# A change to a kernel

A Trainium2 kernel in raw Bass. Each change is traced through the code before it is run; then its result is given, and at the end why.

## The inputs

From the reference program:

~~~python
kernel_name = 'mk_decoder_preln_d1_seqx_r4_21a4c3'
~~~

The reference program's inputs, by name, type and shape:

~~~text
x: float32 [16, 256, 512]
ctx_2048: float32 [16, 256, 512]
L0_attn_Wqkv: float32 [1536, 512]
L0_attn_bqkv: float32 [1536]
L0_attn_Wo: float32 [512, 512]
L0_attn_bo: float32 [512]
L0_xattn_ssm_kernel: float32 [32, 512]
L0_xattn_D: float32 [32]
L0_ffn_gate_w: float32 [8, 512]
L0_ffn_w1: float32 [8, 512, 2048]
L0_ffn_b1: float32 [8, 2048]
L0_ffn_w2: float32 [8, 2048, 512]
L0_ffn_b2: float32 [8, 512]
~~~

## The kernel

This version passes the check below. Parts that the changes do not touch are left out, as marked.

~~~python
from contextlib import ExitStack
import concourse.bass as bass
from concourse import mybir
F32 = mybir.dt.float32
F32R = mybir.dt.float32r
BF16 = mybir.dt.bfloat16
I32 = mybir.dt.int32
U32 = mybir.dt.uint32
ALU = mybir.AluOpType
ACT = mybir.ActivationFunctionType
AX = mybir.AxisListType
P = 128
B, T, C = 16, 256, 512
KT = C // P
# ... lines 15 to 21 left out
def view(ap, offset, dims):
    return bass.AP(tensor=ap.tensor, offset=ap.offset + offset, ap=[list(ap.ap[0])] + [list(d) for d in dims])
def ge(eng, sem, count):
    if isinstance(count, int) and count <= 0:
        return
    eng.wait_ge(sem, count)
# ... lines 28 to 50 left out
TAPW = C + P
KX = CI * B + 64
PAIR = 576
HALVES = ((0, 320), (320, 576))
POOL_LOW = 2
# ... lines 56 to 59 left out
        self.k, self.parity = k, parity
# ... lines 61 to 71 left out
def attention(nc, x, Wqkv, bqkv, Wo, bo, cos_t, sin_t, ssm_kernel, ssm_D, x_mid, taps_d):
    with ExitStack() as ctx:
        def sb(name, shape, dt=F32):
            return ctx.enter_context(nc.sbuf_tensor(name, shape, dt))
        def sem(name):
            return ctx.enter_context(nc.semaphore(name))
        w_stage = sb("w_stage", [P, 4, C])
        y_rows, x_res = w_stage[:, 0:NT, :], w_stage[:, NT:2 * NT, :]
        wT_hi, wT_lo = sb("wT_hi", [P, KT, 3 * C], F32R), sb("wT_lo", [P, KT, 3 * C], F32R)
        woT_hi, woT_lo = sb("woT_hi", [P, KT, C], F32R), sb("woT_lo", [P, KT, C], F32R)
        bias_qk, bias_v, bo_rows = sb("bias_qk", [P, 8]), sb("bias_v", [P, KT]), sb("bo_rows", [P, C])
# ... lines 83 to 85 left out
        x_in = sb("x_in", [P, NT, C])
# ... lines 87 to 103 left out
        const_loaded, x_loaded, res_loaded = sem("const_loaded"), sem("x_loaded"), sem("res_loaded")
# ... lines 105 to 107 left out
        zeroed, const_built = sem("zeroed"), sem("const_built")
# ... lines 109 to 126 left out
        taps = q_rot[0:CH, :, :, :].rearrange("p a b c -> p (a b c)")[:, 0:C]
        taps_backwards = view(taps, C - 1, [[-1, C]])
# ... lines 129 to 137 left out
        def _(sp):
# ... lines 139 to 151 left out
            def body(b0, b1, b2, b3):
                if b3:
                    row3 = sp.snap(b3.n)
                    ge(sp, x_mid_stored, b3.n * 32)
                    sp.dma_start(x_res, x[row3].rearrange("(t p) c -> p t c", p=P)).then_inc(res_loaded, 16)
# ... lines 157 to 177 left out
        def _(pool):
            pool.memset(taps_hi[:, C:TAPW].bitcast(F32), 0.0).then_inc(taps_zeroed, 1)
            pool.memset(taps_lo[:, C:TAPW].bitcast(F32), 0.0).then_inc(taps_zeroed, 1)
            pool.memset(ident[:], 0.0).then_inc(zeroed, 1)
            pool.memset(mask_b[:], 0.0).then_inc(zeroed, 1)
            pool.wait_ge(zeroed, 2)
            pool.affine_select(out=ident[:], in_=ident[:], compare_op=ALU.not_equal, fill=1.0, base=0,
                               pattern=[[-1, P]], channel_multiplier=1).then_inc(zeroed, 1)
            pool.affine_select(out=mask_b[:], in_=mask_b[:], compare_op=ALU.is_ge, fill=MASKED, base=0,
                               pattern=[[-1, P]], channel_multiplier=1).then_inc(const_built, 1)
            pool.wait_ge(zeroed, 3)
            pool.tensor_copy(ident_b[:], ident[:]).then_inc(const_built, 1)
# ... lines 190 to 196 left out
            pool.tensor_copy(taps_hi[:, 0:C], taps_backwards).then_inc(taps_built, 1)
            pool.wait_ge(taps_built, 2)
            pool.tensor_tensor(taps_lo[:, 0:C], taps_backwards, taps_hi[:, 0:C].bitcast(F32), ALU.subtract).then_inc(taps_built, 1)
# ... lines 200 to 207 left out
            def body(b0, b1, b2, b3):
                for s in range(12):
                    if s == 3 and b3:
                        pool.wait_ge(res_loaded, b3.n * 16 + 16)
                        bo_both = view(bo_rows[:], 0, [[0, NT], [1, C]])
# ... lines 213 to 229 left out
        def _(act):
# ... lines 231 to 233 left out
            for k in range(KT):
                src = bqkv[2 * C + k * P:2 * C + (k + 1) * P].rearrange("(p o) -> p o", o=1)
# ... lines 236 to 319 left out
        def _(dve):
            def norm_stats(b):
                dve.wait_ge(x_loaded, b.n * 16 + 16)
                for t in range(NT):
                    dve.bn_stats(stats[:, t, :], x_in[:, t, :]).then_inc(stats_chain, 1)
                for t in range(NT):
                    wait_apart(dve, stats_chain, b.n * 6 + (t + 1), dve_passed)
                    dve.bn_aggr(mean_var[:, t, :], stats[:, t, :]).then_inc(stats_chain, 1)
                dve.wait_ge(stats_chain, b.n * 6 + 4)
                dve.tensor_scalar(var_eps[:], mean_var[:, :, 1], EPS, None, ALU.add).then_inc(stats_chain, 1)
                dve.wait_ge(stats_chain, b.n * 6 + 5)
                dve.tensor_scalar(newt[:].bitcast(I32), var_eps[:].bitcast(I32), 1, None,
                                  ALU.logical_shift_right).then_inc(stats_chain, 1)
                dve.wait_ge(stats_chain, b.n * 6 + 6)
                dve.tensor_scalar(rstd[:].bitcast(I32), newt[:].bitcast(I32), -1.0, MAGIC,
                                  ALU.mult, ALU.add).then_inc(guess_done, 1)
            def norm_apply(b):
                dve.wait_ge(newton_done, b.n * NEWTON + NEWTON)
                for t in range(NT):
                    dve.tensor_scalar(x_in[:, t, :], x_in[:, t, :], mean_var[:, t, 0:1], rstd[:, t:t + 1],
                                      ALU.subtract, ALU.mult).then_inc(xn_done, 1)
            norm_stats(Batch(0, 0))
            for w in range(16):
# ... lines 343 to 345 left out
                dve.tensor_tensor(lo, src, hi.bitcast(F32), ALU.subtract).then_inc(w_lo_done, 1)
                if w == 2:
                    norm_apply(Batch(0, 0))
# ... lines 349 to 358 left out
            def p_low(b, u):
                dve.wait_ge(p_hi_done, b.n * 12 + (u + 1))
                ge(dve, pv_done, b.n * 12 + (u - 1))
                dve.tensor_tensor(p_lo[:, u % 2, :], t_bank[u % 2][:], p_hi[:, u % 2, :].bitcast(F32),
                                  ALU.subtract).then_inc(p_lo_done, 1)
# ... lines 364 to 372 left out
            def body(b0, b1, b2, b3):
                for s in range(12):
# ... lines 375 to 385 left out
                    if s in ROTATED and b1:
                        i = ROTATED.index(s)
                        dve.wait_ge(r_hi_done, b1.n * 4 + (i + 1))
                        dve.tensor_tensor(r_lo[:, i % 2, :], q_rot[:, i % 2].rearrange("p m t -> p (m t)"),
                                          r_hi[:, i % 2, :].bitcast(F32), ALU.subtract).then_inc(r_lo_done, 1)
                    if s in (1, 2) and b1:
                        dve.wait_ge(xt_hi_done, b1.n * 2 + s)
                        cols = slice((s - 1) * P, s * P)
                        dve.tensor_tensor(xT_lo[:, :, cols], bank[:].rearrange("p (k t) -> p k t", k=KT),
                                          xT_hi[:, :, cols].bitcast(F32), ALU.subtract).then_inc(xt_lo_done, 1)
# ... lines 396 to 405 left out
                    if s in (5, 7) and b3:
                        t = (s - 5) // 2
                        dve.wait_ge(yt_hi_done, b3.n * 2 + (t + 1))
                        for k in range(KT):
                            cols = slice(t * P, (t + 1) * P)
                            ins = dve.scalar_tensor_tensor(out=yT_lo[:, k, cols], in0=bank[:, k * P:(k + 1) * P],
                                                           scalar=bias_v[:, k:k + 1], in1=yT_hi[:, k, cols].bitcast(F32),
                                                           op0=ALU.add, op1=ALU.subtract)
                        ins.then_inc(yt_lo_done, 1)
                    if s in (3, 10) and b1:
# ... lines 416 to 418 left out
                        dve.tensor_tensor(vs[:, t, :, 1, :], bank[:].rearrange("p (h d) -> p h d", d=HD),
                                          vs[:, t, :, 0, :].bitcast(F32), ALU.subtract).then_inc(v_lo_done, 1)
                    if s == 3 and b0:
                        norm_stats(b0)
                    if s == 7 and b0:
                        norm_apply(b0)
# ... lines 425 to 432 left out
        def _(pe):
# ... lines 434 to 437 left out
            pe.wait_ge(zeroed, 3)
# ... lines 439 to 446 left out
            pe.wait_ge(const_built, 2)
# ... lines 448 to 503 left out
            def general(s, b1, b3):
# ... lines 505 to 513 left out
                if s in (2, 9) and b1:
# ... lines 515 to 520 left out
                    project_rows((xT_hi, xT_lo), (wT_hi, wT_lo), slice(t * P, (t + 1) * P), slice(2 * C, 3 * C), bank, v_done)
# ... lines 522 to 536 left out
                        pe.wait_ge(qk_out, b1.n * 4 + 1)
                    if not b1:
                        pe.wait_ge(x_mid_done, b3.n * 2)
                        pe.wait_ge(v_lo_done, 2 * B)
                        pe.wait_ge(yt_lo_done, b3.n * 2)
                    pe.wait_ge(y_done, b3.n * 4 + 4)
                    for k in range(KT):
                        ins = pe.transpose(bank[:, k * P:(k + 1) * P], y_rows[:, t, k * P:(k + 1) * P], ident[:])
                    ins.then_inc(yt_done, 1)
                if s in (10, 11) and b3:
                    t = s - 10
                    pe.wait_ge(yt_lo_done, b3.n * 2 + (t + 1))
                    if b1:
                        pe.wait_ge(qk_out, b1.n * 4 + (t + 3))
                    else:
                        pe.wait_ge(x_mid_done, b3.n * 2)
                    project_rows((yT_hi, yT_lo), (woT_hi, woT_lo), slice(t * P, (t + 1) * P), slice(0, C), bank, wo_done)
            def body(b0, b1, b2, b3):
                for s in range(12):
                    if b2:
                        scores(b2, s)
                    if s == 0 and b3:
                        turn_probs(b3, 11)
                    if s >= 1 and b2:
                        turn_probs(b2, s - 1)
                    general(s, b1, b3)
                    if s <= 1 and b3:
                        values(b3, s + 10)
                    if s >= 2 and b2:
                        values(b2, s - 2)
            schedule(pe, body)
def weight_dst(w_qkv, w_o, psum, w):
    if w < 8:
        dst = w_qkv[:, :, w * P:(w + 1) * P].rearrange("p k (d r) -> p k r d", r=GH)
        return dst, psum[w % 8][:].rearrange("p (k r d) -> p k r d", k=KT, r=GH)
    dst = w_qkv[:, :, w * P:(w + 1) * P] if w < 12 else w_o[:, :, (w - 12) * P:(w - 11) * P]
    return dst, psum[w % 8][:].rearrange("p (k o) -> p k o", k=KT)
def rotary_tables():
    import numpy as np
    half = HD // 2
    p = np.arange(half, dtype=np.float32)
    theta = np.power(np.float32(10000.0), -np.power(np.float32(2.0), p) / np.float32(HD)).astype(np.float32)
    angle = np.arange(1, T + 1, dtype=np.float32)[:, None] * theta
    freq = (np.arange(P) // GH) % half
    sign = np.where(np.arange(P) < P // 2, 1.0, -1.0).astype(np.float32)[:, None]
    return np.cos(angle).T[freq].copy(), np.sin(angle).T[freq] * sign
def backwards(rows):
    return view(rows, P - 1, [[P, KT], [-1, P]])
class Head:
    def __init__(self, k, parity):
        self.k, self.parity = k, parity
        self.n = k * 2 + parity
class Step:
    def __init__(self, k, parity):
        self.k, self.parity = k, parity
        self.n = k * 2 + parity
    def head(self, d):
        if isinstance(self.n, int) and not 0 <= self.n + d < CH:
            return None
        return Head(self.k + (self.parity + d) // 2, (self.parity + d) % 2)
def conv_schedule(body):
    def run(eng):
        for n in range(-3, 4):
            body(Step(n // 2, n % 2))
        with eng.Fori(2, 14) as i:
            body(Step(i, 0))
            body(Step(i, 1))
        for n in range(28, 35):
            body(Step(n // 2, n % 2))
    return run
def split_product(pe, out, lhs, rhs, first, last):
    pe.matmul(out, lhs[0], rhs[0], start=first, stop=False)
    pe.matmul(out, lhs[0], rhs[1], start=False, stop=False)
    return pe.matmul(out, lhs[1], rhs[0], start=False, stop=last)
def convolution(nc, x_mid, ctx_in, taps_d, gate_w, logits, x_out, zT_d):
    with ExitStack() as ctx:
        def sb(name, shape, dt=F32):
            return ctx.enter_context(nc.sbuf_tensor(name, shape, dt))
        def sem(name):
            return ctx.enter_context(nc.semaphore(name))
# ... lines 617 to 623 stand in the diff
        kT = sb("kT", [P, KT, KX])
        qT = [sb(f"qT{i}", [P, KT, KX]) for i in range(2)]
        pairs = [sb(f"pairs{i}", [P, KT, PAIR]) for i in range(2)]
        kv_hi, kv_lo = ([sb(f"kv_{w}{i}", [P, KT, PAIR], F32R) for i in range(2)] for w in ("hi", "lo"))
        terms = [sb(f"terms{i}", [P, KT, TERM]) for i in range(2)]
        acc = sb("acc", [P, KT, P])
        zT_hi, zT_lo = sb("zT_hi", [P, KT, P], F32R), sb("zT_lo", [P, KT, P], F32R)
        stats, mean_var = sb("conv_stats", [P, 2, 6]), sb("conv_mean_var", [P, 2, 2])
        var_eps, rstd, newt = sb("conv_var_eps", [P, 2]), sb("conv_rstd", [P, 2]), sb("conv_newt", [P, 2])
        minus_mean, shift = sb("minus_mean", [P, 2]), sb("shift", [P, 2])
        half_var, three_halves = sb("half_var", [P, 2]), sb("three_halves", [P, 1])
        psum = [ctx.enter_context(nc.psum_tensor(f"conv_bank{i}", [P, 512], F32)) for i in range(8)]
        y_bank = (psum[0:2], psum[2:4])
        kT_bank, qT_bank, out_bank, z_bank = psum[4:8]
        logit_bank = z_bank
        names = ("zeroed", "terms_zeroed", "const_built", "gate_loaded", "gate_turned", "gate_split", "ctx_loaded", "mid_loaded", "res_loaded",
                 "ctx_turned", "kT_out", "mid_normed", "mid_turned", "qT_out", "pairs_done", "kv_hi_done", "kv_lo0_done", "kv_lo_done",
                 "conv_done", "terms_done", "half_summed", "acc_done", "acc_turned", "out_done", "out_normed",
                 "z_turned", "z_hi_done", "z_lo_done", "logits_done", "logits_out", "out_stored", "z_stored",
                 "norm_cleared", "stats0_chain", "stats1_chain", "guess_chain", "guess_done", "newton_done", "shift_done",
                 "dve_passed", "pool_passed")
        S = {nm: sem("conv_" + nm) for nm in names}
        taps_loaded = [sem(f"conv_taps_loaded{i}") for i in range(2)]
        stats_chain = [S["stats0_chain"], S["stats1_chain"]]
        mid_v = x_mid.rearrange("s b c -> (s b) c")
        block = ctx.enter_context(nc.Block())
        @block.sync
        def _(sp):
            sp.dma_start(gate_rows[:], gate_w).then_inc(S["gate_loaded"], 16)
            def body(step):
                early, front, split, tail, out = (step.head(d) for d in (3, 2, 1, -1, -2))
                if tail:
                    h = sp.snap(tail.n)
                    ge(sp, S["out_done"], tail.n)
                    sp.dma_start(res_rows[:], mid_v[bass.ds(h * P, P), :]).then_inc(S["res_loaded"], 16)
                if split:
                    h = sp.snap(split.n)
                    ge(sp, S["conv_done"], split.n * 4 - 4)
                    for w, dst in ((0, taps_hi), (1, taps_lo)):
                        band = taps_d[w, h, :]
                        band = bass.AP(tensor=band.tensor, offset=band.offset, ap=[[1, P], [1, C]])
                        sp.dma_start(dst[split.parity][:].bitcast(F32), band).then_inc(taps_loaded[split.parity], 16)
                if early:
                    h = sp.snap(early.n)
                    ge(sp, S["ctx_turned"], early.n)
                    src = ctx_in[:, bass.ds(h * CI, CI), :].rearrange("b i c -> i b c")
# ... lines 670 to 677 stand in the diff
                    sp.dma_start(x_out[h], out_rows[:]).then_inc(S["out_stored"], 16)
                if out:
                    h = sp.snap(out.n)
                    sp.wait_ge(S["z_lo_done"], out.n + 1)
                    sp.dma_start(zT_d[0, h], zT_hi[:].bitcast(F32)).then_inc(S["z_stored"], 16)
                    sp.dma_start(zT_d[1, h], zT_lo[:].bitcast(F32)).then_inc(S["z_stored"], 16)
            conv_schedule(body)(sp)
            sp.wait_ge(S["out_stored"], 16 * CH)
            sp.wait_ge(S["z_stored"], 32 * CH)
        @block.gpsimd
        def _(pool):
            pool.memset(ident[:], 0.0).then_inc(S["zeroed"], 1)
            pool.wait_ge(S["zeroed"], 1)
            pool.affine_select(out=ident[:], in_=ident[:], compare_op=ALU.not_equal, fill=1.0, base=0,
# ... lines 692 to 702 stand in the diff
                    for j, (a, b) in enumerate(((5, 4), (7, 6), (5, 8), (5, 7))):
                        if j >= 2:
# ... lines 705 to 710 stand in the diff
                    ge(pool, S["kv_lo_done"], front.n - 1)
                    k, p = kT[:], pairs[front.parity][:]
                    row = [KX, KT]
                    pool.tensor_tensor(view(p, 0, [[PAIR, KT], [P, 2], [1, P]]), view(k, 0, [row, [0, 2], [1, P]]),
                                       view(k, 0, [row, [B, 2], [1, P]]), ALU.mult).then_inc(S["pairs_done"], 1)
                    pool.tensor_tensor(view(p, 320, [[PAIR, KT], [P, 2], [1, P]]), view(k, 0, [row, [0, 2], [1, P]]),
                                       view(k, 2 * B, [row, [B, 2], [1, P]]), ALU.mult).then_inc(S["pairs_done"], 1)
                    pool.tensor_tensor(view(p, 256, [[PAIR, KT], [1, 64]]), view(k, 0, [row, [1, 64]]),
                                       view(k, 64, [row, [1, 64]]), ALU.mult).then_inc(S["pairs_done"], 1)
            conv_schedule(body)(pool)
        @block.scalar
        def _(act):
            def newton(step):
                done, base = S["newton_done"], (step.n + 1) * NEWTON15
                act.wait_ge(S["guess_done"], step.n + 2)
                act.activation(newt[:], rstd[:], ACT.Square).then_inc(done, 1)
                for i in range(3):
                    act.wait_ge(done, base + 5 * i + 1)
                    for w in range(2):
                        act.activation(newt[:, w:w + 1], newt[:, w:w + 1], ACT.Identity, bias=three_halves[:],
                                       scale=half_var[:, w:w + 1]).then_inc(done, 1)
                    act.wait_ge(done, base + 5 * i + 3)
                    for w in range(2):
                        act.activation(rstd[:, w:w + 1], rstd[:, w:w + 1], ACT.Identity, scale=newt[:, w:w + 1]).then_inc(done, 1)
                    act.wait_ge(done, base + 5 * i + 5)
                    if i < 2:
                        act.activation(newt[:], rstd[:], ACT.Square).then_inc(done, 1)
                for w in range(2):
                    ins = act.activation(shift[:, w:w + 1], minus_mean[:, w:w + 1], ACT.Identity, scale=rstd[:, w:w + 1])
                ins.then_inc(S["shift_done"], 1)
            def norm_apply(step, w, out, rows, done):
                act.wait_ge(S["shift_done"], step.n + 2)
                act.activation(out, rows, ACT.Identity, bias=shift[:, w:w + 1], scale=rstd[:, w:w + 1]).then_inc(done, 1)
            def body(step):
                front, split, out, last = (step.head(d) for d in (2, 1, -2, -3))
                if split:
                    act.wait_ge(S["pairs_done"], split.n * 3 + 3)
                    ge(act, S["conv_done"], split.n * 4 - 4)
                    act.activation(kv_hi[split.parity][:], pairs[split.parity][:], ACT.Copy).then_inc(S["kv_hi_done"], 1)
                if front:
                    act.wait_ge(S["ctx_turned"], front.n + 1)
                    ge(act, S["pairs_done"], front.n * 3)
                    src = kT_bank[:].rearrange("p (k t) -> p k t", k=KT)
                    act.activation(kT[:, :, 0:P], src, ACT.Copy).then_inc(S["kT_out"], 1)
                    act.activation(kT[:, :, P:KX], src[:, :, 0:64], ACT.Copy).then_inc(S["kT_out"], 1)
                if split or out:
                    newton(step)
                if last:
                    at = last.n if isinstance(last.n, int) else act.snap(last.n)
                    act.wait_ge(S["logits_done"], last.n + 1)
                    act.activation(logits[:, bass.ds(at * CI, CI)], logit_bank[:, 0:CI], ACT.Copy).then_inc(S["logits_out"], 1)
                if out:
                    ge(act, S["z_turned"], out.n)
# ... lines 764 to 770 stand in the diff
                    ge(act, S["logits_done"], out.n)
                    act.activation(zT_hi[:], z_bank[:].rearrange("p (k t) -> p k t", k=KT), ACT.Copy).then_inc(S["z_hi_done"], 1)
                if split:
                    act.wait_ge(S["mid_turned"], split.n + 1)
                    ge(act, S["terms_done"], split.n * 4 - 4)
                    src = qT_bank[:].rearrange("p (k t) -> p k t", k=KT)
                    q = qT[split.parity]
                    act.activation(q[:, :, 0:P], src, ACT.Copy).then_inc(S["qT_out"], 1)
                    act.activation(q[:, :, P:KX], src[:, :, 0:64], ACT.Copy).then_inc(S["qT_out"], 1)
            conv_schedule(body)(act)
        @block.vector
        def _(dve):
            for t in terms:
                dve.memset(view(t[:], P, [[TERM, KT], [P + B, 4], [1, B]]), 0.0).then_inc(S["terms_zeroed"], 1)
                dve.memset(view(t[:], 8 * P + 64, [[TERM, KT], [1, 64]]), 0.0).then_inc(S["terms_zeroed"], 1)
            dve.wait_ge(S["gate_turned"], 1)
            src = z_bank[:, 0:KT * CI].rearrange("p (k e) -> p k e", k=KT)
            dve.tensor_copy(gateT_hi[:], src).then_inc(S["gate_split"], 1)
            dve.wait_ge(S["gate_split"], 1)
            dve.tensor_tensor(gateT_lo[:], src, gateT_hi[:].bitcast(F32), ALU.subtract).then_inc(S["gate_split"], 1)
            dve.memset(mean_var[:], 0.0).then_inc(S["norm_cleared"], 1)
            dve.memset(three_halves[:], 1.5).then_inc(S["norm_cleared"], 1)
            dve.wait_ge(S["norm_cleared"], 2)
            dve.wait_ge(S["terms_zeroed"], 4)
            def norm_stats(h, w, rows):
                dve.bn_stats(stats[:, w, :], rows).then_inc(stats_chain[w], 1)
            def norm_mean_var(h, w):
                wait_apart(dve, stats_chain[w], h.n * 2 + 1, S["dve_passed"])
                dve.bn_aggr(mean_var[:, w, :], stats[:, w, :]).then_inc(stats_chain[w], 1)
            def guess(step, n):
                chain, base = S["guess_chain"], step.n * 4 + 8
                front, split, tail, out = (step.head(d) for d in (2, 1, -1, -2))
                if n == 0:
                    if split:
                        dve.wait_ge(S["mid_normed"], split.n + 1)
                    if out:
                        dve.wait_ge(S["out_normed"], out.n + 1)
                    if front:
                        dve.wait_ge(stats_chain[0], front.n * 2 + 2)
                    if tail:
                        dve.wait_ge(stats_chain[1], tail.n * 2 + 2)
                    dve.tensor_scalar(var_eps[:], mean_var[:, :, 1], EPS, None, ALU.add).then_inc(chain, 1)
                    dve.tensor_scalar(minus_mean[:], mean_var[:, :, 0], -1.0, None, ALU.mult).then_inc(chain, 1)
                    dve.tensor_scalar(half_var[:], mean_var[:, :, 1], EPS, -0.5, ALU.add, ALU.mult).then_inc(chain, 1)
                elif n == 1:
                    dve.wait_ge(chain, base + 3)
                    dve.tensor_scalar(newt[:].bitcast(I32), var_eps[:].bitcast(I32), 1, None,
                                      ALU.logical_shift_right).then_inc(chain, 1)
                else:
                    dve.wait_ge(chain, base + 4)
                    dve.tensor_scalar(rstd[:].bitcast(I32), newt[:].bitcast(I32), -1.0, MAGIC,
                                      ALU.mult, ALU.add).then_inc(S["guess_done"], 1)
            def products(h, lb):
                ya, yb = y_bank[lb % 2]
                q, t = qT[h.parity][:, lb, :], terms[h.parity][:, lb, :]
                a, b = ya[:], yb[:]
                if lb == 0:
                    dve.wait_ge(S["qT_out"], h.n * 2 + 2)
                    ge(dve, S["acc_turned"], h.n - 1)
                dve.wait_ge(S["conv_done"], h.n * 4 + (lb + 1))
                two = [[P, 2], [1, P]]
                for out, y, m in (
                    (view(t, 0, [[P + B, 2], [1, P]]), view(a, 0, two), view(q, 0, [[0, 2], [1, P]])),
                    (view(t, 2 * (P + B), [[P + B, 2], [1, P]]), view(b, 0, two), view(q, 0, [[0, 2], [1, P]])),
                    (view(t, 5 * P, [[1, P]]), view(a, P, [[1, P]]), view(q, B, [[1, P]])),
                    (view(t, 6 * P, two), view(b, 0, two), view(q, 2 * B, [[B, 2], [1, P]])),
                    (view(t, 4 * P + 64, [[4 * P - 64, 2], [1, 64]]), view(a, 2 * P, [[0, 2], [1, 64]]), view(q, 0, [[64, 2], [1, 64]])),
                ):
                    ins = dve.tensor_tensor(out, y, m, ALU.mult)
                ins.then_inc(S["terms_done"], 1)
            def body(step):
                front, split, conv, tail, out = (step.head(d) for d in (2, 1, 0, -1, -2))
                if conv:
                    products(conv, 1)
                if tail:
                    dve.wait_ge(S["terms_done"], tail.n * 4 + 4)
                    ge(dve, S["acc_turned"], tail.n)
                    rows = view(terms[tail.parity][:], 0, [[TERM, KT], [1, P], [P, 4]])
                    dve.tensor_reduce(acc[:], rows, AX.X, ALU.add).then_inc(S["acc_done"], 1)
                if conv:
                    products(conv, 2)
                if split:
                    dve.wait_ge(S["kv_hi_done"], split.n + 1)
                    dve.tensor_tensor(kv_lo[split.parity][:, POOL_LOW:KT], pairs[split.parity][:, POOL_LOW:KT],
                                      kv_hi[split.parity][:, POOL_LOW:KT].bitcast(F32),
                                      ALU.subtract).then_inc(S["kv_lo_done"], 1)
                if conv:
# ... lines 858 to 864 stand in the diff
                    ge(dve, S["out_stored"], tail.n * 16)
                    ge(dve, S["out_normed"], tail.n)
                    rows, res = (t[:].rearrange("p (k c) -> p k c", k=KT) for t in (out_rows, res_rows))
                    dve.tensor_tensor(rows, backwards(out_bank[:]), res, ALU.add).then_inc(S["out_done"], 1)
                if front:
                    norm_mean_var(front, 0)
                if tail:
                    dve.wait_ge(S["out_done"], tail.n + 1)
                    norm_stats(tail, 1, out_rows[:])
                if out:
                    dve.wait_ge(S["z_hi_done"], out.n + 1)
                    dve.tensor_tensor(zT_lo[:], z_bank[:].rearrange("p (k t) -> p k t", k=KT), zT_hi[:].bitcast(F32),
                                      ALU.subtract).then_inc(S["z_lo_done"], 1)
                if tail:
                    norm_mean_var(tail, 1)
                if split:
                    products(split, 0)
                if front or tail:
                    guess(step, 0)
                if front or tail:
                    guess(step, 1)
                    guess(step, 2)
            conv_schedule(body)(dve)
        @block.tensor
        def _(pe):
            pe.wait_ge(S["gate_loaded"], 16)
            pe.wait_ge(S["const_built"], 1)
            for k in range(KT):
                ins = pe.transpose(z_bank[:, k * CI:(k + 1) * CI], gate_rows[:, k * P:(k + 1) * P], ident[0:CI, 0:CI])
            ins.then_inc(S["gate_turned"], 1)
            def turn(bank, rows, done):
                for k in range(KT):
                    ins = pe.transpose(bank[:, k * P:(k + 1) * P], rows[:, k * P:(k + 1) * P], ident[:])
                ins.then_inc(done, 1)
            def convolve(h, lb):
                if lb == 0:
                    pe.wait_ge(S["kv_lo0_done"], h.n + 1)
                    pe.wait_ge(S["kv_lo_done"], h.n + 1)
                    pe.wait_ge(taps_loaded[h.parity], h.k * 32 + 32)
                ge(pe, S["terms_done"], h.n * 4 + (lb - 1))
                for mb in range(lb + 1):
                    r = slice(C - (lb - mb + 1) * P, C - (lb - mb) * P)
                    hi, lo = taps_hi[h.parity][:, r], taps_lo[h.parity][:, r]
                    for bank, (c0, c1) in zip(y_bank[lb % 2], HALVES):
                        ins = split_product(pe, bank[:, 0:c1 - c0], (hi, lo),
                                            (kv_hi[h.parity][:, mb, c0:c1], kv_lo[h.parity][:, mb, c0:c1]),
                                            mb == 0, mb == lb)
                ins.then_inc(S["conv_done"], 1)
            def body(step):
                front, split, conv, tail, out, last = (step.head(d) for d in (2, 1, 0, -1, -2, -3))
                if conv:
                    convolve(conv, 1)
                if front:
                    pe.wait_ge(S["ctx_loaded"], front.n * 16 + 16)
                    ge(pe, S["kT_out"], front.n * 2)
                    turn(kT_bank, ctx_rows, S["ctx_turned"])
                if last:
                    pe.wait_ge(S["z_lo_done"], last.n + 1)
                    for k in range(KT):
                        ins = split_product(pe, logit_bank[:, 0:CI], (zT_hi[:, k, :], zT_lo[:, k, :]),
                                            (gateT_hi[:, k, :], gateT_lo[:, k, :]), k == 0, k == KT - 1)
                    ins.then_inc(S["logits_done"], 1)
                if conv:
                    convolve(conv, 2)
                if conv:
                    convolve(conv, 3)
                if tail:
                    pe.wait_ge(S["half_summed"], tail.n * 4 + 4)
                    pe.wait_ge(S["acc_done"], tail.n + 1)
                    ge(pe, S["out_done"], tail.n)
                    for k in range(KT):
                        t = terms[tail.parity][:, k]
                        for n, rows in enumerate((t[:, 5 * P:6 * P], acc[:, k])):
                            ins = pe.matmul(out_bank[:, k * P:(k + 1) * P], rows, ident[:], start=(n == 0), stop=(n == 1))
                    ins.then_inc(S["acc_turned"], 1)
                if out:
                    if isinstance(out.n, int) and out.n == 0:
                        pe.wait_ge(S["gate_split"], 2)
                    pe.wait_ge(S["out_normed"], out.n + 1)
                    ge(pe, S["logits_out"], out.n)
                    turn(z_bank, z_rows, S["z_turned"])
                if split:
                    pe.wait_ge(S["mid_normed"], split.n + 1)
                    ge(pe, S["qT_out"], split.n * 2)
                    turn(qT_bank, q_rows, S["mid_turned"])
                if split:
                    convolve(split, 0)
# ... lines 952 to 957 left out
def experts(nc, logits, x_d, zT_d, w1, b1, w2, b2, out):
    with ExitStack() as ctx:
        def sb(name, shape, dt=F32):
            return ctx.enter_context(nc.sbuf_tensor(name, shape, dt))
        def sem(name):
            return ctx.enter_context(nc.semaphore("moe_" + name))
        w1_hi, w1_lo = sb("w1_hi", [P, FT, KT, P], F32R), sb("w1_lo", [P, FT, KT, P], F32R)
        w2_hi, w2_lo = sb("w2_hi", [P, FT, C], F32R), sb("w2_lo", [P, FT, C], F32R)
        w1_stage, w2_stage = sb("w1_stage", [P, 2, KT, P]), sb("w2_stage", [P, 2, C])
# ... lines 967 to 969 left out
        x_rows = [sb(f"x_rows{i}", [P, TB, C]) for i in range(2)]
        b1_rows, b1_cols, b2_rows = sb("b1_rows", [FT, 2, P]), sb("b1_cols", [P, 2, FT]), sb("b2_rows", [P, 2, C])
# ... lines 972 to 980 left out
        const_built, routed, total_done, exp_done = sem("const_built"), sem("routed"), sem("total_done"), sem("exp_done")
# ... lines 982 to 1001 left out
        def _(sp):
            def load(e, k, parity):
# ... lines 1004 to 1008 left out
                for w, dst in ((0, z_hi), (1, z_lo)):
                    src = zT_d[w, bass.ds(blk, TB)].rearrange("t p k c -> p t (k c)")
                    sp.dma_start(dst[parity][:].rearrange("p t k c -> p t (k c)").bitcast(F32), src).then_inc(z_loaded[parity], 16)
                ge(sp, x_stored[parity], k * 16 if e == 0 else k * 16 * TB + (64 - 4 * 16 * TB))
                sp.dma_start(x_rows[parity][:], x_d[bass.ds(blk, TB)].rearrange("t p c -> p t c")).then_inc(x_loaded[parity], 16)
            def store(e, it, parity):
                at = it if isinstance(it, int) else sp.snap(it)
                if e == 0:
# ... lines 1017 to 1019 left out
                    sp.dma_start(x_d[bass.ds(blk, TB)].rearrange("t p c -> p t c"), x_rows[parity][:]).then_inc(x_stored[parity], 16)
                    return
                for t in range(TB):
# ... lines 1023 to 1025 left out
                    dst = out[:, bass.ds(pos, CI), :].rearrange("b i c -> i b c")
# ... lines 1027 to 1061 left out
        def _(pool):
            pool.memset(ident[:], 0.0).then_inc(const_built, 1)
            pool.wait_ge(const_built, 1)
            pool.affine_select(out=ident[:], in_=ident[:], compare_op=ALU.not_equal, fill=1.0, base=0,
                               pattern=[[-1, FT]], channel_multiplier=1).then_inc(const_built, 1)
# ... lines 1067 to 1075 left out
            for j in range(FT):
# ... lines 1077 to 1081 left out
                pool.tensor_tensor(w1_lo[:, j], w1_stage[:, j % 2], w1_hi[:, j].bitcast(F32), ALU.subtract).then_inc(w_high1, 1)
                pool.wait_ge(w_high1, 3 * j + 3)
                pool.tensor_tensor(w2_lo[:, j], w2_stage[:, j % 2], w2_hi[:, j].bitcast(F32), ALU.subtract).then_inc(w_ready, 1)
# ... lines 1085 to 1112 left out
        def _(dve):
# ... lines 1114 to 1140 left out
            dve.tensor_tensor(own[:], own[:], view(inv[:], 0, [[0, 2], [1, CH]]), ALU.subtract).then_inc(routed, 1)
# ... lines 1142 to 1150 left out
            def low_weights(j):
                for n, (hi, lo, stage) in enumerate(((w1_hi, w1_lo, w1_stage), (w2_hi, w2_lo, w2_stage))):
                    dve.wait_ge(w_high0, 2 * j + n + 1)
                    ins = dve.tensor_tensor(lo[:, j], stage[:, j % 2], hi[:, j].bitcast(F32), ALU.subtract)
# ... lines 1155 to 1158 left out
            def body(e, k, parity):
                it = k * 2 + parity
                for j in range(FT):
# ... lines 1162 to 1165 left out
                    dve.tensor_tensor(h_lo[:, j % 2, :], hid[:, j % 2, :], h_hi[:, j % 2, :].bitcast(F32),
                                      ALU.subtract).then_inc(h_low, 1)
                    if j == 3:
                        at = dve.snap(it * TB)
                        dve.tensor_copy(share_now[:], share[:].rearrange("p n t -> p (n t)")[:, bass.ds(at, TB)]).then_inc(share_out, 1)
# ... lines 1171 to 1186 left out
        def _(pe):
            pe.sem_inc(y_part, 2)
            pe.wait_ge(const_built, 2)
# ... lines 1190 to 1230 left out
def decoder_layer(nc, a, out):
    x_mid = nc.dram_tensor("x_mid", (T, B, C), F32, kind="Internal").ap()
    taps_d = nc.dram_tensor("taps_d", (2, CH, TAPW), F32, kind="Internal").ap()
    x_d = nc.dram_tensor("x_d", (CH, P, C), F32, kind="Internal").ap()
# ... lines 1235 to 1239 left out
def kernel(**inputs):
# ... lines 1241 to 1246 left out
    given.update(cos=cos_t, sin=sin_t)
# ... lines 1248 to 1251 left out
    out = nc.dram_tensor("out_0", (B, T, C), F32, kind="ExternalOutput").ap()
    decoder_layer(nc, args, out)
    return run(nc, [arrays], core_ids=[0]).results[0]["out_0"]
~~~

## The check

Each version is built for the chip and then run in the instruction-level simulator with its race detector on. The run must end, and the outputs must be finite and agree with the reference within bounds. A version can fail by a data race, a semaphore race, a deadlock, NaN or inf, wrong values, a read of memory that it has not written, or a refusal by the build. The simulator fills memory that was never written with NaN and refuses most reads of bytes that still belong to an earlier tile. The race detector takes semaphore waits and drains, with what follows from them, as order. Queue order serves between TensorE's matmuls and transposes, except in the row-tile case below; on another engine it does not order a compute instruction's write after an earlier compute instruction's read, whatever the distance. It also counts as data races, when nothing orders them, two engines on one PSUM bank and 32-partition quadrant, reads included; two matmuls from different row tiles of one tiling mode into one bank and quadrant; and two Pool instructions in which different Q7 cores both read or both write the same 16 partitions, the cores being counted from each operand's start partition. A wait on an engine's compute instruction covers its earlier compute instructions. Most reads of SBUF or PSUM bytes last written under another tensor's name are refused, padding included.

## Change 1, to the kernel above

~~~diff
--- before.py
+++ after.py
@@ -617,7 +617,8 @@
         ident = sb("conv_ident", [P, P])
         gate_rows = sb("gate_rows", [CI, C])
         gateT_hi, gateT_lo = sb("gateT_hi", [P, KT, CI], F32R), sb("gateT_lo", [P, KT, CI], F32R)
-        ctx_rows, mid_rows, res_rows = sb("ctx_rows", [P, C]), sb("mid_rows", [P, C]), sb("res_rows", [P, C])
+        ctx_rows, res_rows = sb("ctx_rows", [P, C]), sb("res_rows", [P, C])
+        mid_rows = [sb(f"mid_rows{i}", [P, C]) for i in range(2)]
         q_rows = sb("q_rows", [P, C])
         out_rows, z_rows = sb("out_rows", [P, C]), sb("z_rows", [P, C])
         taps_hi, taps_lo = ([sb(f"taps_{w}{i}", [P, C], F32R) for i in range(2)] for w in ("hi", "lo"))
@@ -670,8 +671,8 @@
                     sp.dma_start(ctx_rows[:], src).then_inc(S["ctx_loaded"], 16)
                 if front:
                     h = sp.snap(front.n)
-                    ge(sp, S["mid_normed"], front.n)
-                    sp.dma_start(mid_rows[:], mid_v[bass.ds(h * P, P), :]).then_inc(S["mid_loaded"], 16)
+                    ge(sp, S["mid_normed"], front.n - 1)
+                    sp.dma_start(mid_rows[front.parity][:], mid_v[bass.ds(h * P, P), :]).then_inc(S["mid_loaded"], 16)
                 if tail:
                     h = sp.snap(tail.n)
                     sp.wait_ge(S["out_done"], tail.n + 1)
@@ -692,11 +693,6 @@
                                pattern=[[-1, P]], channel_multiplier=1).then_inc(S["const_built"], 1)
             def body(step):
                 front, split, tail = (step.head(d) for d in (2, 1, -1))
-                if split:
-                    pool.wait_ge(S["kv_hi_done"], split.n + 1)
-                    pool.tensor_tensor(kv_lo[split.parity][:, 0:POOL_LOW], pairs[split.parity][:, 0:POOL_LOW],
-                                       kv_hi[split.parity][:, 0:POOL_LOW].bitcast(F32),
-                                       ALU.subtract).then_inc(S["kv_lo0_done"], 1)
                 if tail:
                     pool.wait_ge(S["terms_done"], tail.n * 4 + 4)
                     t = terms[tail.parity]
@@ -705,6 +701,11 @@
                             pool.wait_ge(S["half_summed"], tail.n * 4 + j)
                         pool.tensor_tensor(t[:, :, a * P:(a + 1) * P], t[:, :, a * P:(a + 1) * P],
                                            t[:, :, b * P:(b + 1) * P], ALU.add).then_inc(S["half_summed"], 1)
+                if split:
+                    pool.wait_ge(S["kv_hi_done"], split.n + 1)
+                    pool.tensor_tensor(kv_lo[split.parity][:, 0:POOL_LOW], pairs[split.parity][:, 0:POOL_LOW],
+                                       kv_hi[split.parity][:, 0:POOL_LOW].bitcast(F32),
+                                       ALU.subtract).then_inc(S["kv_lo0_done"], 1)
                 if front:
                     pool.wait_ge(S["kT_out"], front.n * 2 + 2)
                     ge(pool, S["kv_lo0_done"], front.n - 1)
@@ -764,7 +765,7 @@
                     norm_apply(step, 1, z_rows[:], out_rows[:], S["out_normed"])
                 if split:
                     ge(act, S["mid_turned"], split.n)
-                    norm_apply(step, 0, backwards(q_rows[:]), mid_rows[:].rearrange("p (k c) -> p k c", k=KT), S["mid_normed"])
+                    norm_apply(step, 0, backwards(q_rows[:]), mid_rows[split.parity][:].rearrange("p (k c) -> p k c", k=KT), S["mid_normed"])
                 if out:
                     act.wait_ge(S["z_turned"], out.n + 1)
                     ge(act, S["z_stored"], out.n * 32)
@@ -858,7 +859,7 @@
                     products(conv, 3)
                 if front:
                     dve.wait_ge(S["mid_loaded"], front.n * 16 + 16)
-                    norm_stats(front, 0, mid_rows[:])
+                    norm_stats(front, 0, mid_rows[front.parity][:])
                 if tail:
                     dve.wait_ge(S["acc_turned"], tail.n + 1)
                     dve.wait_ge(S["res_loaded"], tail.n * 16 + 16)
~~~

### Trace

1. Hunks in order.
 - Allocation: `mid_rows` becomes two [P, C] fp32 tensors, `mid_rows0` and `mid_rows1`.
 - SP: the mid load wait drops from `mid_normed >= front.n` to `front.n - 1`, and the destination is `mid_rows[front.parity]`. The semaphore is still the single `mid_loaded`.
 - Pool: the `kv_lo0_done` subtract moves from before the tail adds to after them.
 - Act: `norm_apply` reads `mid_rows[split.parity]`.
 - DVE: `norm_stats` reads `mid_rows[front.parity]`.

2. Space and legality. Growth is 2 KiB per partition. The convolution's large tensors are pairs at 18 KiB, kv at 36 KiB and terms at about 36 KiB, with the rest near 40 KiB, far from the roughly 208 KiB usable. Shapes and dtypes match the old ones.

3. Do parities agree? Head n is loaded into buffer n%2. DVE reads it as front n, also n%2. Act reads it one step later as split n, and `step.head` gives that parity n%2 as well. Inside the Fori, k shifts but parity is static. Indexing holds.

4. Can load n overwrite a buffer still in use? The previous user is head n-2. `mid_normed >= n-1` means its `norm_apply` finished. That apply waited `shift_done`, which follows newton, `guess_done` and `stats_chain`, so the DVE read of head n-2 is covered too. For n=0 and n=1 the buffers are fresh. The bytes are safe from overwriting.

5. Pool move. At step s, tail = s-1 waits `terms_done >= 4s`, produced by `products(conv,3)` in DVE step s-1. That needs convolutions of head s-1 only, whose kv_lo0 came at Pool step s-2. Does anything it waits for need kv_lo0 of head s+1? PE uses it in `convolve(split, 0)`, last in step s, after PE's wait on `half_summed`. No cycle appears.

6. Pool buffers after the move. `kv_hi_done >= split.n+1` still implies `conv_done >= split.n*4-4`, so kv_lo of head split-2 has been consumed. The front block still follows with `kv_lo0_done >= front.n-1` and `kv_lo_done >= front.n-1`, which together cover the pairs of head front-2. This hunk closes.

7. `mid_loaded` counts two loads now. Can both be in flight? The old wait `mid_normed >= n` forced head n-1 to be loaded, measured and normed before load n was issued. The new one covers only n-2, so other SP waits must supply the order.

8. First trips on SP. Step -2: early=1 waits `ctx_turned >= 1`, then front=0 issues load 0 with no wait. Step -1: no tail; split=0 waits `conv_done >= -4`, skipped; early=2 waits `ctx_turned >= 2`; front=1 has `ge(sp, mid_normed, 0)`, skipped, and load 1 is issued.

9. Does `ctx_turned >= 2` imply that load 0 landed? PE step -1 turns ctx head 1 after `ctx_loaded >= 32` and `kT_out >= 2`. The kT copies of head 0 are in Act step -2, where there is no newton (split and out are both absent). The start of PE needs only the gate load and Pool's constant. Nothing in the chain touches `mid_loaded`. Loads 0 and 1 can therefore be in flight together.

10. DVE step -2 waits `mid_loaded >= 0*16 + 16`. Per the Trainium skill on DMA, each of up to 16 engines posts its own +1, and completion is not FIFO per issuing queue. Two in-flight DMAs on one semaphore let the later one's increments fill the earlier one's count. The sixteen can be a mix from loads 0 and 1, and `bn_stats` on `mid_rows[0]` may read before all of it has landed.

11. Later trips. n=2 at SP step 0 waits `mid_normed >= 1`, which needs guess of step -2, i.e. stats of head 0 only; load 1 may be outstanding. In the middle, n=10: SP step 7 waits `out_done >= 7` for tail 6 after issuing load 9, and DVE raises that increment after its `mid_loaded` wait for head 9. So the steady state is ordered, as is the last trip, n=31. The exposure is in the opening trips, before a tail exists. By contrast, taps, with two heads in flight, use one `taps_loaded` semaphore per parity.

12. Weighing. The Pool move and buffer reuse close. The shared `mid_loaded` wait at head 0, with loads 0 and 1 unordered, can be met by different increments on the first trip. An early read of `mid_rows0` is its consequence, so a data-race report is second. Wrong values depend on timing. The forecast is a semaphore race.

Verdict before the run: it fails with a semaphore race (chance of passing: 7 in 100).

### Result

The version failed with a semaphore race.

~~~text
SemaphoreRace: SP (I-7918) increments semaphore 169:conv_mid_loaded from 16 to 32 and is not ordered after DVE (I-9061)'s wait for it >= 16, which can be met by SP (I-7913) (incremented it to 16) and also by this update: on hardware the wait may pass after either.
~~~

## Trying a fix

Steps 7 to 12 found this fault. `conv_mid_loaded` is the shared semaphore, SP's I-7913 and I-7918 are loads 0 and 1, and DVE's I-9061 is the head 0 wait for 16. A repair needs one count per `mid_rows` buffer; a longer SP wait would undo the prefetch.

~~~diff
--- before.py
+++ after.py
@@ -638,5 +638,5 @@
         kT_bank, qT_bank, out_bank, z_bank = psum[4:8]
         logit_bank = z_bank
-        names = ("zeroed", "terms_zeroed", "const_built", "gate_loaded", "gate_turned", "gate_split", "ctx_loaded", "mid_loaded", "res_loaded",
+        names = ("zeroed", "terms_zeroed", "const_built", "gate_loaded", "gate_turned", "gate_split", "ctx_loaded", "res_loaded",
                  "ctx_turned", "kT_out", "mid_normed", "mid_turned", "qT_out", "pairs_done", "kv_hi_done", "kv_lo0_done", "kv_lo_done",
                  "conv_done", "terms_done", "half_summed", "acc_done", "acc_turned", "out_done", "out_normed",
@@ -646,4 +646,5 @@
         S = {nm: sem("conv_" + nm) for nm in names}
         taps_loaded = [sem(f"conv_taps_loaded{i}") for i in range(2)]
+        mid_loaded = [sem(f"conv_mid_loaded{i}") for i in range(2)]
         stats_chain = [S["stats0_chain"], S["stats1_chain"]]
         mid_v = x_mid.rearrange("s b c -> (s b) c")
@@ -673,5 +674,5 @@
                     h = sp.snap(front.n)
                     ge(sp, S["mid_normed"], front.n - 1)
-                    sp.dma_start(mid_rows[front.parity][:], mid_v[bass.ds(h * P, P), :]).then_inc(S["mid_loaded"], 16)
+                    sp.dma_start(mid_rows[front.parity][:], mid_v[bass.ds(h * P, P), :]).then_inc(mid_loaded[front.parity], 16)
                 if tail:
                     h = sp.snap(tail.n)
@@ -859,5 +860,5 @@
                     products(conv, 3)
                 if front:
-                    dve.wait_ge(S["mid_loaded"], front.n * 16 + 16)
+                    dve.wait_ge(mid_loaded[front.parity], front.k * 16 + 16)
                     norm_stats(front, 0, mid_rows[front.parity][:])
                 if tail:
~~~

Head n is load `front.k + 1` of its parity, so the wait counts exactly its own buffer. Load n+2, the next on that semaphore, waits `mid_normed >= n + 1`, which follows the DVE wait for load n through `guess_done` and `shift_done`. One semaphore is added in total. The residual risk is a fault in the moved Pool block that the first message hid, or a left-out use of the old name; both look small. Chance of passing: 92 in 100.

The patched version passed the check.

The pass confirms one count per buffer; the patched version was not run on a chip, and no run tested the Pool move alone. The patch cures the fault and gives up only one more semaphore. The cause's "a longer SP wait would undo the prefetch" is too strong: waiting for the previous head's `bn_stats` would still issue a load before that head's `mid_normed`, losing only two loads in flight.

## Why change 1 failed

The rule behind the message: an increment that can meet a wait for at least a count must be ordered after that wait, or after the increments that the wait counted. In the earlier kernel, `ge(sp, S["mid_normed"], front.n)` put the previous head's statistics, and so its DVE wait, before each new load.

On a chip the statistics could be taken from stale rows: the Trainium skill on DMA reports stale reads when two DMAs in flight share a semaphore (not run here).

The trace in hindsight. The forecast was right. Steps 8 to 10 decided it.
Step 11 is false in "The exposure is in the opening trips, before a tail exists". Load 3 is issued in SP step 1, where tail is 0. It precedes that step's wait for `out_done` at 1. `mid_normed >= 2` reaches back only to head 1's statistics, and `ctx_turned >= 4` reaches back through `terms_done >= 4`, ahead of DVE's wait for head 2. Loads 1, 2 and 3 are exposed; order begins with load 4.
The failing run settles only the pair at 16 and 32. The pass of the patched version supports the closures on buffer reuse and the Pool move.

To carry over. When a DMA destination is double-buffered and its issue wait is relaxed by one, check in every trip, the opening ones included, whether each load that shares a completion semaphore is ordered after the wait for the load before it, or after that load's completion. If it is not, give each slot its own semaphore and its own count, or add that order.
